# Stage 1: numbering of the shared PSUM bank uses and placement of the residual step

A Trainium2 kernel in raw Bass, reviewed for correctness before it was run.

## The reference

~~~python
import numpy as np
import jax
import jax.numpy as jnp
def _softmax(x, axis=-1):
    return jax.nn.softmax(x, axis=axis)
def _gelu(x):
    return jax.nn.gelu(x, approximate=True)
def _silu(x):
    return jax.nn.silu(x)
def _sigmoid(x):
    return jax.nn.sigmoid(x)
def _layernorm(x, axis=-1, eps=1e-05):
    m = jnp.mean(x, axis=axis, keepdims=True)
    v = jnp.var(x, axis=axis, keepdims=True)
    return (x - m) / jnp.sqrt(v + eps)
def _scatter_add(tgt, idx, src, axis=0):
    return tgt.at[idx].add(src)
def _segment_sum(src, seg, n):
    return jax.ops.segment_sum(src, seg, n)
kernel_name = 'mk_seq_postln_d1_jaxref_r4_e660eb'
def setup_inputs(seed: int=0):
    np.random.seed(seed)
    _w = jnp.asarray
    def _L0_attn_setup():
        import jax, jax.numpy as jnp
        import numpy as np
        import math
        EPS = 1e-05
        K = 4
        N = 16
        def _causal_depthwise_conv(x, w, b):
            c = x.shape[-1]
            y = jax.lax.conv_general_dilated(x, w, window_strides=(1,), padding=[(K - 1, 0)], dimension_numbers=('NWC', 'WIO', 'NWC'), feature_group_count=c)
            return y + b
        key = jax.random.key(seed)
        b, l, d = (1, 512, 256)
        di = 2 * d
        dt_rank = math.ceil(d / 16)
        ks = jax.random.split(key, 8)
        s = 0.02
        return {'x': jax.random.normal(ks[0], (b, l, d), jnp.float32), 'norm_scale': jnp.ones((d,), jnp.float32), 'w_in': jax.random.normal(ks[1], (d, 4 * d), jnp.float32) * s, 'conv_w': jax.random.normal(ks[2], (K, 1, di), jnp.float32) * 0.2, 'conv_b': jnp.zeros((di,), jnp.float32), 'A_log': jax.random.normal(ks[3], (di, N), jnp.float32) * 0.5, 'D': jax.random.normal(ks[4], (di,), jnp.float32) * 0.1, 'w_xproj': jax.random.normal(ks[5], (di, dt_rank + 2 * N), jnp.float32) * s, 'w_dt': jax.random.normal(ks[6], (dt_rank, di), jnp.float32) * s, 'b_dt': jnp.zeros((di,), jnp.float32), 'w_out': jax.random.normal(ks[7], (di, d), jnp.float32) * s}
    _L0_attn_in = _L0_attn_setup()
    def _L0_ffn_setup():
        import jax, jax.numpy as jnp
        import numpy as np
        D, H, O, E, TOPK = (256, 1024, 256, 8, 2)
        B, S = (4, 256)
        key = jax.random.key(seed)
        ks = jax.random.split(key, 12)
        std = 0.02
        return {'hidden_states': jax.random.normal(ks[0], (B, S, D), dtype=jnp.float32), 'norm_weight': jnp.ones((D,), dtype=jnp.float32), 'router_w': jax.random.normal(ks[1], (E, D), dtype=jnp.float32) * std, 'sw1': jax.random.normal(ks[2], (D, H), dtype=jnp.float32) * (1.0 / np.sqrt(D)), 'sb1': jnp.zeros((H,), dtype=jnp.float32), 'sw2': jax.random.normal(ks[3], (H, O), dtype=jnp.float32) * (1.0 / np.sqrt(H)), 'sb2': jnp.zeros((O,), dtype=jnp.float32), 'ew1': jax.random.normal(ks[4], (E, D, H), dtype=jnp.float32) * (1.0 / np.sqrt(D)), 'eb1': jnp.zeros((E, H), dtype=jnp.float32), 'ew2': jax.random.normal(ks[5], (E, H, O), dtype=jnp.float32) * (1.0 / np.sqrt(H)), 'eb2': jnp.zeros((E, O), dtype=jnp.float32)}
    _L0_ffn_in = _L0_ffn_setup()
    _d = {'L0_attn_x': _L0_attn_in['x'], 'L0_attn_norm_scale': _L0_attn_in['norm_scale'], 'L0_attn_w_in': _L0_attn_in['w_in'], 'L0_attn_conv_w': _L0_attn_in['conv_w'], 'L0_attn_conv_b': _L0_attn_in['conv_b'], 'L0_attn_A_log': _L0_attn_in['A_log'], 'L0_attn_D': _L0_attn_in['D'], 'L0_attn_w_xproj': _L0_attn_in['w_xproj'], 'L0_attn_w_dt': _L0_attn_in['w_dt'], 'L0_attn_b_dt': _L0_attn_in['b_dt'], 'L0_attn_w_out': _L0_attn_in['w_out'], 'L0_ffn_norm_weight': _L0_ffn_in['norm_weight'], 'L0_ffn_router_w': _L0_ffn_in['router_w'], 'L0_ffn_sw1': _L0_ffn_in['sw1'], 'L0_ffn_sb1': _L0_ffn_in['sb1'], 'L0_ffn_sw2': _L0_ffn_in['sw2'], 'L0_ffn_sb2': _L0_ffn_in['sb2'], 'L0_ffn_ew1': _L0_ffn_in['ew1'], 'L0_ffn_eb1': _L0_ffn_in['eb1'], 'L0_ffn_ew2': _L0_ffn_in['ew2'], 'L0_ffn_eb2': _L0_ffn_in['eb2']}
    _x0 = _d['L0_attn_x']
    _d['L0_attn_x'] = jax.random.normal(jax.random.fold_in(jax.random.key(seed), 1), (4, 1024, 256), dtype=_x0.dtype)
    del _x0
    return _d
def reference(L0_attn_x, L0_attn_norm_scale, L0_attn_w_in, L0_attn_conv_w, L0_attn_conv_b, L0_attn_A_log, L0_attn_D, L0_attn_w_xproj, L0_attn_w_dt, L0_attn_b_dt, L0_attn_w_out, L0_ffn_norm_weight, L0_ffn_router_w, L0_ffn_sw1, L0_ffn_sb1, L0_ffn_sw2, L0_ffn_sb2, L0_ffn_ew1, L0_ffn_eb1, L0_ffn_ew2, L0_ffn_eb2):
    def _L0_attn_ref(x, norm_scale, w_in, conv_w, conv_b, A_log, D, w_xproj, w_dt, b_dt, w_out):
        import jax, jax.numpy as jnp
        import numpy as np
        import math
        EPS = 1e-05
        K = 4
        N = 16
        def _causal_depthwise_conv(x, w, b):
            c = x.shape[-1]
            y = jax.lax.conv_general_dilated(x, w, window_strides=(1,), padding=[(K - 1, 0)], dimension_numbers=('NWC', 'WIO', 'NWC'), feature_group_count=c)
            return y + b
        dt_rank = w_dt.shape[0]
        h = x * jax.lax.rsqrt(jnp.mean(x * x, axis=-1, keepdims=True) + EPS) * norm_scale
        h = h @ w_in
        xs, res = jnp.split(h, 2, axis=-1)
        res = jax.nn.silu(res)
        xs = jax.nn.silu(_causal_depthwise_conv(xs, conv_w, conv_b))
        proj = xs @ w_xproj
        delta, B, C = jnp.split(proj, [dt_rank, dt_rank + N], axis=-1)
        delta = jax.nn.softplus(delta @ w_dt + b_dt)
        A = -jnp.exp(A_log)
        deltaA = jnp.exp(delta[..., None] * A)
        deltaBx = (delta * xs)[..., None] * B[:, :, None, :]
        def combine(e_i, e_j):
            a_i, b_i = e_i
            a_j, b_j = e_j
            return (a_i * a_j, a_j * b_i + b_j)
        _, ys = jax.lax.associative_scan(combine, (deltaA, deltaBx), axis=1)
        y = jnp.einsum('blcn,bln->blc', ys, C)
        out = (y + xs * D) * res
        return x + out @ w_out
    def _L0_ffn_ref(hidden_states, norm_weight, router_w, sw1, sb1, sw2, sb2, ew1, eb1, ew2, eb2):
        import jax, jax.numpy as jnp
        import numpy as np
        D, H, O, E, TOPK = (256, 1024, 256, 8, 2)
        B, S = (4, 256)
        b, s, d = hidden_states.shape
        var = jnp.mean(jnp.square(hidden_states), axis=-1, keepdims=True)
        normed = hidden_states * jax.lax.rsqrt(var + 1e-08) * norm_weight
        shared = jnp.maximum(normed @ sw1 + sb1, 0.0) @ sw2 + sb2
        flat = normed.reshape(-1, d)
        T = flat.shape[0]
        probs = jax.nn.sigmoid(flat @ router_w.T)
        scores, idx = jax.lax.top_k(probs, TOPK)
        w = scores / (jnp.sum(scores, axis=-1, keepdims=True) + 1e-06)
        comb = jnp.zeros((T, E), dtype=flat.dtype)
        comb = comb.at[jnp.arange(T)[:, None], idx].add(w)
        h = jnp.maximum(jnp.einsum('td,edh->teh', flat, ew1) + eb1[None, :, :], 0.0)
        eo = jnp.einsum('teh,eho->teo', h, ew2) + eb2[None, :, :]
        routed = jnp.einsum('teo,te->to', eo, comb)
        return shared + routed.reshape(b, s, -1)
    x = L0_attn_x
    x = _layernorm(x + _L0_attn_ref(x, L0_attn_norm_scale, L0_attn_w_in, L0_attn_conv_w, L0_attn_conv_b, L0_attn_A_log, L0_attn_D, L0_attn_w_xproj, L0_attn_w_dt, L0_attn_b_dt, L0_attn_w_out), axis=-1)
    x = _layernorm(x + _L0_ffn_ref(x, L0_ffn_norm_weight, L0_ffn_router_w, L0_ffn_sw1, L0_ffn_sb1, L0_ffn_sw2, L0_ffn_sb2, L0_ffn_ew1, L0_ffn_eb1, L0_ffn_ew2, L0_ffn_eb2), axis=-1)
    return x
_drawn_inputs = setup_inputs
def setup_inputs(seed=0):
    import zlib
    import numpy as np
    out = dict(_drawn_inputs(seed))
    spreads = {'L0_attn_norm_scale': (1.0, 0.6),
     'L0_attn_conv_b': (0.0, 0.8),
     'L0_attn_b_dt': (0.0, 0.8),
     'L0_ffn_norm_weight': (1.0, 0.2),
     'L0_ffn_sb1': (0.0, 0.1),
     'L0_ffn_sb2': (0.0, 0.1),
     'L0_ffn_eb1': (0.0, 0.1),
     'L0_ffn_eb2': (0.0, 0.1)}
    factors = {'L0_attn_w_in': 8.0,
     'L0_attn_conv_w': 8.0,
     'L0_attn_A_log': 8.0,
     'L0_attn_D': 8.0,
     'L0_attn_w_xproj': 8.0,
     'L0_attn_w_dt': 8.0,
     'L0_attn_w_out': 8.0}
    for name, (base, spread) in spreads.items():
        noise = np.random.default_rng([zlib.crc32(name.encode()), seed]).standard_normal(out[name].shape)
        drawn = base * np.exp(spread * noise) if base else spread * noise
        out[name] = jnp.asarray(drawn.astype(out[name].dtype))
    for name, factor in factors.items():
        out[name] = (out[name] * factor).astype(out[name].dtype)
    return out
~~~

## The kernel before

This version deadlocked:

~~~text
DeadlockException: Deadlock detected!
simulate(): machine quiescent with 28 timeline(s) still parked — deadlock:
  core 0 I-134: parked on SemWait { wait: SyncWait { sync_type: semaphore, id: 130, ant_name: Some("y_acc"), wait_mode: sem_ge_imm, wait_value: Some(17), wait_reg: None }, receive_overhead_ns: 35 }
  core 0 I-136: parked on DeviceAcquire { device: Engine { engine: Pool, component: WAIT_STAGE }, role: OTHER, parts: DeviceParts { mask: 65535, mode: 0 } }
  core 0 I-1574: parked on SemWait { wait: SyncWait { sync_type: semaphore, id: 108, ant_name: Some("p_full"), wait_mode: sem_ge_imm, wait_value: Some(41), wait_reg: None }, receive_overhead_ns: 8 }
  core 0 I-1576: parked on DeviceAcquire { device: Engine { engine: Activation, component: WAIT_STAGE }, role: OTHER, parts: DeviceParts { mask: 65535, mode: 0 } }
  core 0 I-1578: parked on DeviceAcquire { device: Engine { engine: Activation, component: WAIT_STAGE }, role: OTHER, parts: DeviceParts { mask: 65535, mode: 0 } }
  core 0 I-1580: parked on DeviceAcquire { device: Engine { engine: Activation, component: WAIT_STAGE }, role: OTHER, parts: DeviceParts { mask: 65535, mode: 0 } }
  core 0 I-1582: parked on DeviceAcquire { device: Engine { engine: Activation, component: WAIT_STAGE }, role: OTHER, parts: DeviceParts { mask: 65535, mode: 0 } }
  core 0 I-1584: parked on DeviceAcquire { device: Engine { engine: Activation, component: WAIT_STAGE }, role: OTHER, parts: DeviceParts { mask: 65535, mode: 0 } }
[cut]
~~~

Parts that the change does not touch are left out, as marked.

~~~python
from contextlib import ExitStack
import concourse.bass as bass
from concourse import mybir
ALU = mybir.AluOpType
ACT = mybir.ActivationFunctionType
F32 = mybir.dt.float32
I32 = mybir.dt.int32
U32 = mybir.dt.uint32
AX_X = mybir.AxisListType.X
ds = bass.ds
P = 128
TC = 512
NSUB = TC // P
class Chain:
    def __init__(self, eng, sem):
        self.eng, self.sem, self.before, self.n = eng, sem, 0, 0
    def start(self, before):
        self.before, self.n = before, 0
    def done(self, instruction):
        instruction.then_inc(self.sem, 1)
        self.n += 1
        return self
    def wait(self):
        self.eng.wait_ge(self.sem, self.before + self.n)
def build(nc, x, norm_scale, w_in, conv_w, conv_b, A_log, D_skip, w_xproj, w_dt, b_dt, w_out,
          norm_weight, router_w, sw1, sb1, sw2, sb2, ew1, eb1, ew2, eb2, out):
    NB, L, D = x.shape
    T = NB * L
    NT = T // TC
    HALVES = L // TC
    NSUBS = T // P
    DI = w_in.shape[1] // 2
    CH = DI // P
    N = A_log.shape[1]
    R = w_dt.shape[0]
    K = conv_w.shape[0]
    DC = D // P
    E, H = eb1.shape
    HC = H // P
    O = ew2.shape[2]
    TOPK = 2
    MC = 2 * CH
    assert HALVES == 2 and D == O
    REGION = T + P
    NBLK = (TOPK * T + E * (P - 1)) // P
    NBLK += NBLK % 2
    SPARE = NBLK - TOPK * T // P
    ROWS = E * REGION + SPARE * P
    xt = x.rearrange("b l d -> (b l) d")
    ot = out.rearrange("b l d -> (b l) d")
    bc_dram = nc.dram_tensor("bc_dram", [2, 2 * N, TC], F32).ap()
    rows_dram = nc.dram_tensor("rows_dram", [ROWS, D], F32).ap()
    eo_dram = nc.dram_tensor("eo_dram", [NBLK * P, O], F32).ap()
# ... lines 54 to 66 left out
    with ExitStack() as whole:
        def sem(name):
            return whole.enter_context(nc.semaphore(name))
        def alloc(ctx):
            return lambda name, shape, dt=F32: ctx.enter_context(nc.sbuf_tensor(name, shape, dt))
# ... lines 72 to 83 left out
        psY = whole.enter_context(nc.psum_tensor("psY", [P, CH, TC], F32))
        psA = whole.enter_context(nc.psum_tensor("psA", [P, 2, TC], F32))
        psP = whole.enter_context(nc.psum_tensor("psP", [P, 2, TC], F32))
        def vec(name, i=0):
            a = vec_at[name] + i
            return vecs[:, a:a + 1]
        stage1 = ExitStack()
        sb = alloc(stage1)
# ... lines 92 to 110 left out
        NX = 3
        X = sb("X", [P, NX, CH, TC])
        NBC = 3
# ... lines 114 to 126 left out
        NH = 2
# ... lines 128 to 184 left out
        xr_ready = sem("xr_ready")
        p_full = sem("p_full")
        p_free = [sem(f"p_free{i}") for i in range(2)]
        xraw_ready = sem("xraw_ready")
        bcw_done = sem("bcw_done")
# ... lines 190 to 212 left out
        v_ready = sem("v_ready")
        sq_ready = sem("sq_ready")
        x2_ready = sem("x2_ready")
        ss_ready = sem("ss_ready")
        nrm_ready = sem("nrm_ready")
        d_link = sem("d_link")
        tr_full = sem("tr_full")
        nT_ready = sem("nT_ready")
        logit_full = sem("logit_full")
        prob_ready = sem("prob_ready")
        sel_ready = sem("sel_ready")
        pos_full = sem("pos_full")
        slots_ready = sem("slots_ready")
        scattered = sem("scattered")
        h_full = sem("h_full")
        relu_done = sem("relu_done")
        o_done = sem("o_done")
        acc_done = sem("acc_done")
        table_ready = sem("table_ready")
        zeroed = sem("zeroed")
        s_eb2 = sem("s_eb2")
        xb_here = [sem(f"xb_here{i}") for i in range(2)]
        T_done = sem("T_done")
        nTb_ready = sem("nTb_ready")
        A_done = sem("A_done")
        hs_ready = sem("hs_ready")
        HT_done = sem("HT_done")
        hb_ready = sem("hb_ready")
        hr_ready = sem("hr_ready")
        B_done = sem("B_done")
        eo_ready = sem("eo_ready")
        eo_out = [sem(f"eo_out{i}") for i in range(2)]
        slots4_ready = sem("slots4_ready")
        gathered = [sem(f"gathered{i}") for i in range(2)]
        v4_ready = sem("v4_ready")
        sq4_ready = sem("sq4_ready")
        f_link = sem("f_link")
        fin_ready = sem("fin_ready")
        out_done = [sem(f"out_done{i}") for i in range(2)]
        block = whole.enter_context(nc.Block())
        ORDER = ([("T", d) for d in range(DC)] + [("I", m) for m in range(CH)] + [("C", c) for c in range(CH)]
                 + [("I", CH), ("X", 0)] + [("D", c) for c in range(CH)]
                 + [("I", m) for m in range(CH + 1, MC)] + [("O", 0), ("O", 1)])
        USES = len(ORDER)
        assert USES % 2 == 1
        def place(half, use):
            return (half + (use[0] == "O")) * USES + ORDER.index(use)
        def skipped(b, half, use):
            return 0 if isinstance(b, int) and b == 0 and half == 0 and use[0] != "O" else 1
        def bank_of(half, use):
            return place(half, use) % 2
        def uses_before(b, half, use):
            return b * USES + (place(half, use) // 2 - skipped(b, half, use))
        def tile_count(b, half, per, add=0):
            return b * (2 * per) + (half * per + add)
        def pwait(eng, b, half, use):
            eng.wait_ge(p_full, b * (2 * USES) + (place(half, use) + 1 - 2 * skipped(b, half, use)))
            return psP[:, bank_of(half, use), :]
        def evacuated(eng, b, half, *uses):
            for use in uses:
                eng.wait_ge(p_free[bank_of(half, use)], uses_before(b, half, use) + 1)
        def following(b, half):
            return (b, 1) if half == 0 else (b + 1, 0)
        def previous(b, half):
            return (b, 0) if half == 1 else (b - 1, 1)
        def settled(eng):
            eng.sem_inc(s_passed, 1)
        def after(eng, sem, count):
            if not isinstance(count, int) or count > 0:
                eng.wait_ge(sem, count)
        def stage1_over(eng):
            for i in range(2):
                eng.wait_ge(p_free[i], NT * USES // 2)
        def stage3_over(eng):
            for i in range(2):
                eng.wait_ge(eo_out[i], 16 * (NBLK // 2))
        LINKS2 = 31
        LINKS4 = 17
        W1_DMAS = len(vec_parts) + 5
        SETUP = 3 + K * CH + CH + 1
        UBC = [len(range(i, N, NBC)) for i in range(NBC)]
        @block.gpsimd
        def _(pool):
            nc.gpsimd.memset(ident[:], 0.0).then_inc(s_const, 1)
            nc.gpsimd.memset(tri[:], 1.0).then_inc(s_const, 1)
            nc.gpsimd.memset(ones[:], 1.0).then_inc(s_const, 1)
            pool.wait_ge(s_const, 3)
            nc.gpsimd.affine_select(out=ident[:], in_=ident[:], compare_op=ALU.not_equal, fill=1.0, base=0,
                                    pattern=[[-1, P]], channel_multiplier=1).then_inc(s_const, 1)
            nc.gpsimd.affine_select(out=tri[:], in_=tri[:], compare_op=ALU.is_gt, fill=0.0, base=0,
                                    pattern=[[1, P]], channel_multiplier=-1).then_inc(s_const, 1)
            def correct(b, half):
                pool.wait_ge(t1_ready, tile_count(b, half, 1, 1))
                pool.wait_ge(l_ready, tile_count(b, half, 1, 1))
                nc.gpsimd.tensor_tensor(spe[:], spe[:], delta[:, half], ALU.subtract).then_inc(sp_link, 1)
            def softplus_sum(b, half):
                pool.wait_ge(sp_link, tile_count(b, half, 1, 1))
                pool.wait_ge(r_ready, tile_count(b, half, 1, 1))
                nc.gpsimd.tensor_tensor(delta[:, half], spr[:], spe[:], ALU.add).then_inc(delta_ready, 1)
            def input_scale(b, half):
                pool.wait_ge(delta_ready, tile_count(b, half, 1, 1))
                nc.gpsimd.tensor_tensor(u[:, half], delta[:, half], xs[:], ALU.mult).then_inc(u_ready, 1)
            def input_step(b, half, n):
                if n == 0:
                    pool.wait_ge(u_ready, tile_count(b, half, 1, 1))
                pool.wait_ge(bc_here[n % NBC], tile_count(b, half, 16 * UBC[n % NBC], 16 * (n // NBC + 1)))
                after(pool, y_acc, tile_count(b, half, N, n - NX + 1 if n >= NX else 0))
                nc.gpsimd.tensor_tensor(X[:, n % NX], u[:, half],
                                        bc[:, n % NBC, 0:1, :].broadcast_to([P, CH, TC]),
                                        ALU.mult).then_inc(bx_ready, 1)
            def period(b, half, first=False, last=False):
                for n in range(N):
                    input_step(b, half, n)
                if not last:
                    for stage in (correct, softplus_sum, input_scale):
                        stage(*following(b, half))
            for stage in (correct, softplus_sum, input_scale):
                stage(0, 0)
            period(0, 0, first=True)
            period(0, 1)
            with pool.Fori(1, NB - 1) as b:
                for half in range(HALVES):
                    period(b, half)
            period(NB - 1, 0)
            period(NB - 1, 1, last=True)
            stage1_over(pool)
            nc.gpsimd.memset(lower[:], 1.0).then_inc(s_c2, 1)
# ... lines 340 to 373 left out
            one_pass(0)
            with pool.Fori(1, NB) as b:
                one_pass(b)
        @block.sync
        def _(sp):
            sp.dma_start(xall[:], xt.rearrange("(t p) d -> p t d", p=P)).then_inc(s_x, 16)
            for name, src, n in vec_parts:
                sp.dma_start(vrows[vec_at[name]:vec_at[name] + n, :], src).then_inc(s_w1, 16)
            sp.dma_start(A_s[:], A_log.rearrange("(c p) n -> p c n", p=P)).then_inc(s_w1, 16)
            sp.dma_start(w_in_s[:], w_in.rearrange("(c p) n -> p c n", p=P)).then_inc(s_w1, 16)
# ... lines 384 to 389 left out
            def load_bc(b, half, n):
                after(sp, hc_ready, tile_count(b, half, N, n - NBC + 1 if n >= NBC else 0))
                src = bc_dram[half].rearrange("(w n) t -> n w t", w=2)[n:n + 1]
                sp.dma_start(bc[:, n % NBC], src.broadcast_to([P, 2, TC])).then_inc(bc_here[n % NBC], 16)
            def period(b, half, first=False, last=False):
                sp.wait_ge(bcw_done, tile_count(b, half, 16, 16))
                for n in range(N):
                    load_bc(b, half, n)
                    if n == 10 and not last:
                        store_bc(*following(b, half))
            store_bc(0, 0)
            period(0, 0, first=True)
            period(0, 1)
            with sp.Fori(1, NB - 1) as b:
                for half in range(HALVES):
                    period(b, half)
            period(NB - 1, 0)
            period(NB - 1, 1, last=True)
            stage1_over(sp)
            sp.dma_start(rw[:], router_w).then_inc(s_w2, 16)
# ... lines 410 to 424 left out
            sp.dma_start(eb2_s[:], eb2.rearrange("(a e) n -> a e n", a=1).broadcast_to([P, E, O])).then_inc(s_eb2, 16)
            def load_block(i, par):
                row = sp.value_load(block_row[0:1, ds(i, 1)], min_val=0, max_val=ROWS - P)
                sp.dma_start(xb[:, par, :], rows_dram[ds(row, P), :]).then_inc(xb_here[par], 16)
            def store_block(i, par):
                sp.wait_ge(eo_ready, i + 1)
                sp.dma_start(eo_dram[ds(i * P, P), :], eo[:, par, :]).then_inc(eo_out[par], 16)
            for i in range(2):
                load_block(i, i)
            def one_pass(t):
                for par in range(2):
                    sp.wait_ge(T_done, t * 2 + (par + 1))
                    load_block(t * 2 + (par + 2), par)
                    store_block(t * 2 + par, par)
            one_pass(0)
            with sp.Fori(1, NBLK // 2 - 1) as t:
                one_pass(t)
            for par in range(2):
                store_block(NBLK - 2 + par, par)
            def one_pass(b):
                for half in range(HALVES):
                    sp.wait_ge(fin_ready, b * HALVES + (half + 1))
                    sp.dma_start(ot.rearrange("(t p) d -> p t d", p=P)[:, ds(b * (HALVES * NSUB) + half * NSUB, NSUB), :],
                                 fin[:, half]).then_inc(out_done[half], 16)
            one_pass(0)
            with sp.Fori(1, NB) as b:
                one_pass(b)
            for half in range(HALVES):
                sp.wait_ge(out_done[half], 16 * NB)
        @block.scalar
        def _(act):
            act.wait_ge(s_x, 16)
            for t in range(NSUBS):
                ins = nc.scalar.activation(spe[:, 0, 0:D], xall[:, t, :], ACT.Square,
                                           accum_out=rstd1[:, t:t + 1]).then_inc(s_ssq, 1)
                act.wait_ge(s_ssq, t + 1)
            act.wait_ge(s_setup, 1)
            nc.scalar.activation(rstd1[:], rstd1[:], ACT.Sqrt).then_inc(s_ssq, 1)
            act.wait_ge(s_w1, W1_DMAS * 16)
            nc.scalar.activation(A_s[:], A_s[:], ACT.Exp).then_inc(s_ssq, 1)
            act.wait_ge(s_vecT, 1)
            nc.scalar.activation(vecs[:], psP[:, 0, 0:NV], ACT.Copy).then_inc(s_vecs, 1)
            act.wait_ge(s_vecs, 1)
            def read(b, half, use, out_, func, rows=P, **kw):
                src = pwait(act, b, half, use)[0:rows, :]
                nc.scalar.activation(out_, src, func, **kw).then_inc(p_free[bank_of(half, use)], 1)
            def read_rows(b, half, d):
                read(b, half, ("T", d), xnT[:, d, :], ACT.Copy, scale=vec("norm_scale", d))
            def read_in(b, half, m):
                if m < CH:
                    read(b, half, ("I", m), xraw[:, half, m, K - 1:], ACT.Copy)
                else:
                    read(b, half, ("I", m), res[:, half, m - CH, :], ACT.Copy)
            def halo(b, half):
                if half == 1:
                    evacuated(act, b, 1, ("I", CH - 2), ("I", CH - 1))
                    nc.scalar.activation(xraw[:, 1, :, 0:K - 1], xraw[:, 0, :, TC:TC + K - 1],
                                         ACT.Copy).then_inc(xraw_ready, 1)
            def read_conv(b, half, c):
                if c == 0:
                    after(act, u_ready, tile_count(b, half, 1, 0))
                read(b, half, ("C", c), xs[:, c, :], ACT.Identity, bias=vec("conv_b", c))
            def silu_xs(b, half):
                evacuated(act, b, half, ("C", CH - 2), ("C", CH - 1))
                nc.scalar.activation(xs[:], xs[:], ACT.Silu).then_inc(xs_ready, 1)
            def silu_gate(b, half):
                evacuated(act, b, half, ("I", MC - 2), ("I", MC - 1))
                nc.scalar.activation(res[:, half], res[:, half], ACT.Silu).then_inc(res_ready, 1)
            def read_proj(b, half):
                read(b, half, ("X", 0), proj[:], ACT.Copy, rows=R + 2 * N)
            def read_dt(b, half, c):
                src = pwait(act, b, half, ("D", c))
                nc.scalar.activation(spe[:, c, :], src, ACT.Abs, bias=vec("b_dt", c))
                read(b, half, ("D", c), spr[:, c, :], ACT.Relu, bias=vec("b_dt", c))
            def exp_ln(b, half):
                evacuated(act, b, half, ("D", CH - 2), ("D", CH - 1))
                nc.scalar.activation(spe[:], spe[:], ACT.Exp, scale=-1.0).then_inc(e_ready, 1)
                act.wait_ge(e_ready, tile_count(b, half, 1, 1))
                nc.scalar.activation(u[:, half], spe[:], ACT.Ln, bias=1.0).then_inc(l_ready, 1)
            ACT_PARTS = {(1, 1): [(read_rows, 0)], (1, 3): [(read_rows, 1)],
                         (2, 1): [(read_in, 0)], (2, 3): [(read_in, 1)],
                         (3, 1): [(read_in, 2)], (3, 3): [(read_in, 3), (halo,)],
                         (4, 3): [(read_conv, 0)], (5, 3): [(read_conv, 1)], (6, 3): [(read_conv, 2)],
                         (7, 3): [(read_conv, 3), (silu_xs,)],
                         (8, 3): [(read_in, 4)],
                         (9, 3): [(read_proj,)],
                         (10, 1): [(read_dt, 0)], (10, 3): [(read_dt, 1)],
                         (11, 1): [(read_dt, 2)], (11, 3): [(read_dt, 3), (exp_ln,)],
                         (12, 3): [(read_in, 5)], (13, 3): [(read_in, 6)],
                         (14, 3): [(read_in, 7), (silu_gate,)]}
            def prep_part(at, b, half):
                for part, *which in ACT_PARTS.get(at, ()):
                    part(b, half, *which)
            def decay(b, half, n, c):
                if n == 0 and c == 0:
                    act.wait_ge(delta_ready, tile_count(b, half, 1, 1))
                v = n * CH + c
                after(act, scan_done, tile_count(b, half, N * CH, v - 1 if v >= 2 else 0))
                nc.scalar.activation(psA[:, c % 2, :], delta[:, half, c, :], ACT.Exp,
                                     scale=A_s[:, c, n:n + 1]).then_inc(dA_ready, 1)
            def period(b, half, first=False, last=False):
                for n in range(N):
                    for c in range(CH):
                        decay(b, half, n, c)
                        if not last:
                            prep_part((n, c), *following(b, half))
            for at in sorted(ACT_PARTS):
                prep_part(at, 0, 0)
            period(0, 0, first=True)
            period(0, 1)
            with act.Fori(1, NB - 1) as b:
                for half in range(HALVES):
                    period(b, half)
            period(NB - 1, 0)
            period(NB - 1, 1, last=True)
            stage1_over(act)
            act.wait_ge(rwT_full, 1)
            nc.scalar.activation(rwT[:], psA[:, 0, 0:DC * E].rearrange("p (c e) -> p c e", c=DC),
                                 ACT.Copy).then_inc(rwT_ready, 1)
            def one_pass(k):
# ... lines 545 to 560 left out
                for m in range(HC):
                    act.wait_ge(h_full, k * HC + (m + 1))
                    after(act, o_done, k * HC + max(m - 1, 0))
                    nc.scalar.activation(hT2[:, m % NH, :], psP[:, m % 2, :], ACT.Relu,
                                         bias=vec("sb1", m)).then_inc(relu_done, 1)
            one_pass(0)
            with act.Fori(1, NT) as k:
                one_pass(k)
            def scale_rows(i, par):
                act.wait_ge(T_done, i + 1)
                for d in range(DC):
                    ins = nc.scalar.activation(nTb[:, par, d, :], psP[:, 0, d * P:(d + 1) * P], ACT.Copy,
                                               scale=vec("norm_weight", d))
                ins.then_inc(nTb_ready, 1)
# ... lines 575 to 592 left out
            one_pass(0)
            with act.Fori(1, NB) as b:
                one_pass(b)
        @block.vector
        def _(dve):
# ... lines 598 to 615 left out
                    ins = nc.vector.tensor_scalar(xr[:, s, :], xall[:, k * NSUB + s, :],
                                                  rstd1[:, ds(k * NSUB + s, 1)], None, ALU.mult)
                ins.then_inc(xr_ready, 1)
            def one_plus_e(b, half):
                dve.wait_ge(e_ready, tile_count(b, half, 1, 1))
                nc.vector.tensor_scalar(delta[:, half], spe[:], 1.0, -1.0, ALU.add, ALU.add).then_inc(t1_ready, 1)
            def relu_plus_ln(b, half):
                dve.wait_ge(l_ready, tile_count(b, half, 1, 1))
                nc.vector.tensor_tensor(spr[:], spr[:], u[:, half], ALU.add).then_inc(r_ready, 1)
            def scan(b, half, n, c):
                dve.wait_ge(dA_ready, tile_count(b, half, N * CH, n * CH + c + 1))
                start = carry[:, c, n:n + 1] if half else 0.0
                nc.vector.tensor_tensor_scan(X[:, n % NX, c, :], psA[:, c % 2, :], X[:, n % NX, c, :], start,
                                             ALU.mult, ALU.add).then_inc(scan_done, 1)
            def keep_state(b, half, n):
                dve.wait_ge(scan_done, tile_count(b, half, N * CH, (n + 1) * CH))
                nc.vector.tensor_copy(carry[:, :, n:n + 1], X[:, n % NX, :, TC - 1:TC]).then_inc(carry_done, 1)
            def output_step(b, half, n):
                dve.wait_ge(scan_done, tile_count(b, half, N * CH, (n + 1) * CH))
                if half == 0:
                    dve.wait_ge(carry_done, b * N + (n + 1))
                nc.vector.tensor_tensor(X[:, n % NX], X[:, n % NX],
                                        bc[:, n % NBC, 1:2, :].broadcast_to([P, CH, TC]),
                                        ALU.mult).then_inc(hc_ready, 1)
            def step(b, half, n):
                dve.wait_ge(bx_ready, tile_count(b, half, N, n + 1))
                if half and n == 0:
                    dve.wait_ge(carry_done, b * N + N)
                for c in range(CH):
                    scan(b, half, n, c)
                    if c == 0 and n and half == 0:
                        keep_state(b, half, n - 1)
                    if c == 1 and n:
                        output_step(b, half, n - 1)
            def gate(b, half):
                dve.wait_ge(y_acc, tile_count(b, half, N, N))
                dve.wait_ge(res_ready, tile_count(b, half, 1, 1))
                nc.vector.tensor_tensor(res[:, half], psY[:], res[:, half], ALU.mult).then_inc(z_done, 1)
            def residual(b, half):
                k = b * HALVES + half
                for j in range(2):
                    src = pwait(dve, b, half, ("O", j)).rearrange("p (s d) -> p s d", s=2)
                    rows = xall[:, ds(k * NSUB + 2 * j, 2), :]
                    nc.vector.scalar_tensor_tensor(out=rows, in0=rows, scalar=2.0, in1=src,
                                                   op0=ALU.mult, op1=ALU.add).then_inc(
                        p_free[bank_of(half, ("O", j))], 1)
            def period(b, half, first=False, last=False):
                if not last:
                    norm_rows(*following(b, half), before=(b, half))
                for n in range(N):
                    step(b, half, n)
                    if n == 2 and not first:
                        residual(*previous(b, half))
                    if n == 12 and not last:
                        one_plus_e(*following(b, half))
                    if n == 13 and not last:
                        relu_plus_ln(*following(b, half))
                if half == 0:
                    keep_state(b, half, N - 1)
                output_step(b, half, N - 1)
                gate(b, half)
            norm_rows(0, 0)
            one_plus_e(0, 0)
            relu_plus_ln(0, 0)
            period(0, 0, first=True)
            period(0, 1)
            with dve.Fori(1, NB - 1) as b:
                for half in range(HALVES):
                    period(b, half)
            period(NB - 1, 0)
            period(NB - 1, 1, last=True)
            residual(NB - 1, 1)
            stage1_over(dve)
            dve.wait_ge(s_c2, 6)
            dve.wait_ge(s_w2, 4 * 16)
            link = Chain(dve, d_link)
            def tile2(k):
                rows = xall[:, ds(k * NSUB, NSUB), :]
                def row(s):
                    return xall[:, k * NSUB + s, :]
                settled(dve)
                for s in range(NSUB):
                    ins = nc.vector.bn_stats(out=st6[:, s, :], in_=row(s))
                link.done(ins).wait()
                settled(dve)
                for s in range(NSUB):
                    ins = nc.vector.bn_aggr(out=mv[:, s, :], in_=st6[:, s, :])
                link.done(ins).wait()
                nc.vector.tensor_scalar(sc[:, 0, :], mv[:, :, 1], 1e-5, None, ALU.add).then_inc(v_ready, 1)
                dve.wait_ge(sq_ready, k * 2 + 1)
                link.done(nc.vector.reciprocal(sc[:, 2, :], sc[:, 1, :])).wait()
                for s in range(NSUB):
                    ins = nc.vector.tensor_scalar(row(s), row(s), mv[:, s, 0:1], sc[:, 2, s:s + 1],
                                                  ALU.subtract, ALU.mult)
                ins.then_inc(x2_ready, 1)
                dve.wait_ge(ss_ready, k * NSUB + NSUB)
                nc.vector.tensor_scalar(sc[:, 4, :], sc[:, 3, :], 1.0 / D, 1e-8, ALU.mult, ALU.add).then_inc(v_ready, 1)
# ... lines 713 to 811 left out
            def add_b2(i, par, turn, e):
                dve.wait_ge(B_done, i + 1)
                after(dve, eo_out[par], turn * 16)
                nc.vector.tensor_tensor(eo[:, par, :], psP[:, 1, 0:O], eb2_s[:, e, :], ALU.add).then_inc(eo_ready, 1)
            def block3(i, par, turn, last=False):
                e = dve.value_load(block_exp[0:1, ds(i, 1)], min_val=0, max_val=E - 1)
                add_b1(i, par, e)
                if not last:
                    copy_h(i + 1, 1 - par)
                add_b2(i, par, turn, e)
# ... lines 822 to 836 left out
                dve.wait_ge(gathered[half], b * (16 * TOPK * NSUB) + 16 * TOPK * NSUB)
                for j in range(TOPK):
                    for s in range(NSUB):
                        link4.done(nc.vector.scalar_tensor_tensor(
                            out=xall[:, t0 + s, :], in0=gat[:, half, s, j, :], scalar=wts[:, j, ds(t0 + s, 1)],
                            in1=xall[:, t0 + s, :], op0=ALU.mult, op1=ALU.add))
                    link4.wait()
                settled(dve)
                for s in range(NSUB):
                    link4.done(nc.vector.bn_stats(out=st6f[:, half, s, :], in_=xall[:, t0 + s, :]))
                link4.wait()
                settled(dve)
                for s in range(NSUB):
                    link4.done(nc.vector.bn_aggr(out=mvf[:, half, s, :], in_=st6f[:, half, s, :]))
                link4.wait()
                nc.vector.tensor_scalar(scf[:, half, 0, :], mvf[:, half, :, 1], 1e-5, None, ALU.add).then_inc(v4_ready, 1)
                dve.wait_ge(sq4_ready, b * HALVES + (half + 1))
                link4.done(nc.vector.reciprocal(scf[:, half, 1, :], scf[:, half, 1, :])).wait()
                after(dve, out_done[half], b * 16)
                for s in range(NSUB):
                    ins = nc.vector.tensor_scalar(fin[:, half, s, :], xall[:, t0 + s, :], mvf[:, half, s, 0:1],
                                                  scf[:, half, 1, s:s + 1], ALU.subtract, ALU.mult)
                ins.then_inc(fin_ready, 1)
            link4 = Chain(dve, f_link)
            for half in range(HALVES):
                hand_slots(0, half)
            def one_pass(b):
                link4.start(b * (HALVES * LINKS4))
                for half in range(HALVES):
                    tile4(b, half)
                    hand_slots(b + 1, half)
                assert link4.n == HALVES * LINKS4, link4.n
            one_pass(0)
            with dve.Fori(1, NB - 1) as b:
                one_pass(b)
            link4.start((NB - 1) * (HALVES * LINKS4))
            for half in range(HALVES):
                tile4(NB - 1, half)
        @block.tensor
        def _(pe):
            pe.wait_ge(s_const, 5)
            pe.wait_ge(s_w1, W1_DMAS * 16)
            nc.tensor.transpose(psP[0:P, 0, 0:NV], vrows[0:NV, :], ident[0:NV, 0:NV]).then_inc(s_vecT, 1)
            pe.wait_ge(s_setup, SETUP)
            def fill(b, half, use):
                i = bank_of(half, use)
                after(pe, p_free[i], uses_before(b, half, use))
                return psP[:, i, :]
            def transposes(b, half, d):
                pe.wait_ge(xr_ready, tile_count(b, half, 1, 1))
                dst = fill(b, half, ("T", d))
                for s in range(NSUB):
                    ins = nc.tensor.transpose(dst[:, s * P:(s + 1) * P], xr[:, s, d * P:(d + 1) * P], ident[:])
                ins.then_inc(p_full, 1)
            def in_proj(b, half, m):
                dst = fill(b, half, ("I", m))
                if m == 0:
                    evacuated(pe, b, half, ("T", 0), ("T", 1))
                for d in range(DC):
                    ins = nc.tensor.matmul(dst, w_in_s[:, d, m * P:(m + 1) * P], xnT[:, d, :],
                                           start=(d == 0), stop=(d == DC - 1))
                ins.then_inc(p_full, 1)
            def conv(b, half, c):
                dst = fill(b, half, ("C", c))
                if c == 0:
                    evacuated(pe, b, half, ("I", CH - 2), ("I", CH - 1))
                if half == 1 and c == 0:
                    pe.wait_ge(xraw_ready, b + 1)
                for j in range(K):
                    ins = nc.tensor.matmul(dst, convd[:, j * CH + c, :], xraw[:, half, c, j:j + TC],
                                           start=(j == 0), stop=(j == K - 1))
                ins.then_inc(p_full, 1)
            def x_proj(b, half):
                dst = fill(b, half, ("X", 0))
                pe.wait_ge(xs_ready, tile_count(b, half, 1, 1))
                for c in range(CH):
                    ins = nc.tensor.matmul(dst[0:R + 2 * N, :], w_xp_s[:, c, :], xs[:, c, :],
                                           start=(c == 0), stop=(c == CH - 1))
                ins.then_inc(p_full, 1)
            def dt_proj(b, half, c):
                dst = fill(b, half, ("D", c))
                if c == 0:
                    evacuated(pe, b, half, ("X", 0))
                nc.tensor.matmul(dst, w_dt_s[:, c * P:(c + 1) * P], proj[0:R, :],
                                 start=True, stop=True).then_inc(p_full, 1)
            PE_PARTS = {0: [(transposes, 0), (transposes, 1)], 1: [(in_proj, 0), (in_proj, 1)],
                        2: [(in_proj, 2), (in_proj, 3)], 3: [(conv, 0)], 4: [(conv, 1)], 5: [(conv, 2)],
                        6: [(conv, 3)], 7: [(in_proj, 4)], 8: [(x_proj,)], 9: [(dt_proj, 0), (dt_proj, 1)],
                        10: [(dt_proj, 2), (dt_proj, 3)], 11: [(in_proj, 5)], 12: [(in_proj, 6)],
                        13: [(in_proj, 7)]}
            def prep_part(n, b, half):
# ... lines 928 to 939 left out
            def out_proj(b, half):
                pe.wait_ge(z_done, tile_count(b, half, 1, 1))
                for j in range(2):
                    dst = fill(b, half, ("O", j))
                    for i in range(2):
                        s = 2 * j + i
                        for c in range(CH):
                            ins = nc.tensor.matmul(dst[:, i * D:(i + 1) * D], res[:, half, c, s * P:(s + 1) * P],
                                                   w_out_s[:, c, :], start=(c == 0), stop=(c == CH - 1))
                    ins.then_inc(p_full, 1)
            def period(b, half, first=False, last=False):
                skip(b, half)
                if not first:
                    out_proj(*previous(b, half))
                for n in range(N):
                    if not last:
                        prep_part(n, *following(b, half))
                    add_state(b, half, n)
            for n in sorted(PE_PARTS):
                prep_part(n, 0, 0)
            period(0, 0, first=True)
            period(0, 1)
            with pe.Fori(1, NB - 1) as b:
                for half in range(HALVES):
                    period(b, half)
            period(NB - 1, 0)
            period(NB - 1, 1, last=True)
            out_proj(NB - 1, 1)
            stage1_over(pe)
            pe.wait_ge(s_w2, 4 * 16)
# ... lines 970 to 973 left out
            def up(k, m):
                after(pe, relu_done, k * HC + max(m - 1, 0))
                for d in range(DC):
                    ins = nc.tensor.matmul(psP[:, m % 2, :], sw1_s[:, d, m * P:(m + 1) * P], nT[:, d, :],
                                           start=(d == 0), stop=(d == DC - 1))
                ins.then_inc(h_full, 1)
# ... lines 980 to 1018 left out
            def rows_T(i, par, turn):
                pe.wait_ge(xb_here[par], turn * 16 + 16)
                after(pe, nTb_ready, i)
                for d in range(DC):
                    ins = nc.tensor.transpose(psP[:, 0, d * P:(d + 1) * P], xb[:, par, d * P:(d + 1) * P], ident[:])
                ins.then_inc(T_done, 1)
            def expert_up(i, par):
# ... lines 1026 to 1040 left out
            def expert_down(i, par):
# ... lines 1042 to 1044 left out
                for m in range(HC):
                    ins = nc.tensor.matmul(psP[:, 1, 0:O], hT[:, par, m, :], ew2_s[:, e, m, :],
                                           start=(m == 0), stop=(m == HC - 1))
                ins.then_inc(B_done, 1)
# ... lines 1049 to 1066 left out
_INS = ['x', 'norm_scale', 'w_in', 'conv_w', 'conv_b', 'A_log', 'D', 'w_xproj', 'w_dt', 'b_dt', 'w_out']
_FFN = ['norm_weight', 'router_w', 'sw1', 'sb1', 'sw2', 'sb2', 'ew1', 'eb1', 'ew2', 'eb2']
def kernel(**inputs):
# ... lines 1070 to 1075 left out
    for name in ['L0_attn_' + n for n in _INS] + ['L0_ffn_' + n for n in _FFN]:
        a = _np.ascontiguousarray(inputs[name])
        arrays[f"in_{name}_dram"] = a
        args.append(nc.dram_tensor(f"in_{name}_dram", a.shape, _mybir.dt.from_np(a.dtype), kind="ExternalInput").ap())
    shape = inputs['L0_attn_x'].shape
    args.append(nc.dram_tensor("out_0_dram", shape, _mybir.dt.float32, kind="ExternalOutput").ap())
    build(nc, *args)
    r = _run(nc, [arrays], core_ids=[0])
    return r.results[0]["out_0_dram"]
~~~

## The change

Stage 1 passes every matmul result other than the state sum through two alternating PSUM banks, counted by `p_full` and `p_free`. The change makes the use number depend on the batch, so that the output projection of the last half-tile, which has no following preparation, takes the next free position. It also has the vector engine add the previous half-tile's projection into `xall` right after state 0 instead of after state 2. The two banks are then handed back before the next half-tile's transposes need them.

~~~diff
--- before.py
+++ after.py
@@ -254,24 +254,28 @@
                  + [("I", CH), ("X", 0)] + [("D", c) for c in range(CH)]
                  + [("I", m) for m in range(CH + 1, MC)] + [("O", 0), ("O", 1)])
         USES = len(ORDER)
         assert USES % 2 == 1
-        def place(half, use):
-            return (half + (use[0] == "O")) * USES + ORDER.index(use)
+        def place(b, half, use):
+            if use[0] != "O":
+                return half * USES + ORDER.index(use)
+            if isinstance(b, int) and (b, half) == (NB - 1, 1):
+                return half * USES + ORDER.index(use) + 2
+            return (half + 1) * USES + ORDER.index(use)
         def skipped(b, half, use):
             return 0 if isinstance(b, int) and b == 0 and half == 0 and use[0] != "O" else 1
-        def bank_of(half, use):
-            return place(half, use) % 2
+        def bank_of(b, half, use):
+            return place(b, half, use) % 2
         def uses_before(b, half, use):
-            return b * USES + (place(half, use) // 2 - skipped(b, half, use))
+            return b * USES + (place(b, half, use) // 2 - skipped(b, half, use))
         def tile_count(b, half, per, add=0):
             return b * (2 * per) + (half * per + add)
         def pwait(eng, b, half, use):
-            eng.wait_ge(p_full, b * (2 * USES) + (place(half, use) + 1 - 2 * skipped(b, half, use)))
-            return psP[:, bank_of(half, use), :]
+            eng.wait_ge(p_full, b * (2 * USES) + (place(b, half, use) + 1 - 2 * skipped(b, half, use)))
+            return psP[:, bank_of(b, half, use), :]
         def evacuated(eng, b, half, *uses):
             for use in uses:
-                eng.wait_ge(p_free[bank_of(half, use)], uses_before(b, half, use) + 1)
+                eng.wait_ge(p_free[bank_of(b, half, use)], uses_before(b, half, use) + 1)
         def following(b, half):
             return (b, 1) if half == 0 else (b + 1, 0)
         def previous(b, half):
             return (b, 0) if half == 1 else (b - 1, 1)
@@ -466,9 +470,9 @@
             nc.scalar.activation(vecs[:], psP[:, 0, 0:NV], ACT.Copy).then_inc(s_vecs, 1)
             act.wait_ge(s_vecs, 1)
             def read(b, half, use, out_, func, rows=P, **kw):
                 src = pwait(act, b, half, use)[0:rows, :]
-                nc.scalar.activation(out_, src, func, **kw).then_inc(p_free[bank_of(half, use)], 1)
+                nc.scalar.activation(out_, src, func, **kw).then_inc(p_free[bank_of(b, half, use)], 1)
             def read_rows(b, half, d):
                 read(b, half, ("T", d), xnT[:, d, :], ACT.Copy, scale=vec("norm_scale", d))
             def read_in(b, half, m):
                 if m < CH:
@@ -657,15 +661,15 @@
                     src = pwait(dve, b, half, ("O", j)).rearrange("p (s d) -> p s d", s=2)
                     rows = xall[:, ds(k * NSUB + 2 * j, 2), :]
                     nc.vector.scalar_tensor_tensor(out=rows, in0=rows, scalar=2.0, in1=src,
                                                    op0=ALU.mult, op1=ALU.add).then_inc(
-                        p_free[bank_of(half, ("O", j))], 1)
+                        p_free[bank_of(b, half, ("O", j))], 1)
             def period(b, half, first=False, last=False):
                 if not last:
                     norm_rows(*following(b, half), before=(b, half))
                 for n in range(N):
                     step(b, half, n)
-                    if n == 2 and not first:
+                    if n == 0 and not first:
                         residual(*previous(b, half))
                     if n == 12 and not last:
                         one_plus_e(*following(b, half))
                     if n == 13 and not last:
@@ -878,9 +882,9 @@
             pe.wait_ge(s_w1, W1_DMAS * 16)
             nc.tensor.transpose(psP[0:P, 0, 0:NV], vrows[0:NV, :], ident[0:NV, 0:NV]).then_inc(s_vecT, 1)
             pe.wait_ge(s_setup, SETUP)
             def fill(b, half, use):
-                i = bank_of(half, use)
+                i = bank_of(b, half, use)
                 after(pe, p_free[i], uses_before(b, half, use))
                 return psP[:, i, :]
             def transposes(b, half, d):
                 pe.wait_ge(xr_ready, tile_count(b, half, 1, 1))
~~~

## The check

The check is the build for the chip, then a run in the instruction-level simulator with its race detector on. The run must end, and the outputs must be finite and agree with the reference within bounds. The ways it can end:

A. it passes
B. a data race: two accesses to the same memory (SBUF, PSUM or DRAM) that nothing orders, a PSUM bank conflict among them
C. a semaphore race: a wait that different increments can meet, or an increment or clear that is not ordered with a wait and can change what the wait sees
D. deadlock or hang: instructions wait on each other for ever, whether the build finds the cycle, the simulator stops, or the run times out
E. NaN or inf turns up in an output or on the way
F. wrong values: finite, but they differ from the reference by more than the check allows
G. a read of memory that was never written or still holds another tile's data, or an access out of bounds
H. the build refuses the kernel: no space, an operand or instruction that the hardware rules do not allow, or a check of the builder such as low-precision accumulation
I. the chip stops the program with an error

## The review, before the run

Sizes: NB=4, CH=4, N=16, DC=2, MC=8. `ORDER` therefore has 21 entries, with T at 0-1, I6 and I7 at 17-18, and O at 19-20.

**Old cycle.** In period (0,1) the scalar engine, after decay (1,1), waits for T0 of (1,0) through `p_full` ≥ 41. That transpose waits in `fill` for `p_free[0]` ≥ 20, which is the release of O0 of (0,0). The release came only after `step(…, 2)`, whose scans need decays that the scalar engine had not reached.

With `if n == 0 and not first`, the residual needs only decays (0,0)-(0,3), which precede any `ACT_PARTS` entry. It also needs `out_proj(previous)`. That needs `z_done` from the gate ending the previous period, plus I6 and I7 of the current half-tile, evacuated at (13,3) and (14,3) of that period. The cycle is gone.

**Rest of a period.**
- T0 and T1 follow the residual, and the scalar engine reads them at (1,1) and (1,3).
- `add_state(0)` needs `output_step(0)`, issued in step 1 after scan c=1. That needs decay (1,1), which precedes `read_rows`.
- `in_proj` 0 waits for (1,3), `conv` 0 for (3,3), `x_proj` for (7,3), `dt_proj` 0 for (9,3) and `in_proj` 7 for (12,3). Each scalar read needs a PE result from the same or an earlier n, issued before that n's `add_state`.
- Pool's `input_step(n)` needs `add_state(n-3)`, and the SP load needs `output_step(n-3)`. Neither closes a loop.

**Counts.** The real position is b·42 + place − 2·skipped.

| Use | Positions |
|---|---|
| P(0,0) | 0-18 |
| P(0,1) | 19-37 |
| O(0,0) | 38-39 |
| P(1,0) | 40-58 |
| O(0,1) | 59-60 |
| P(3,1) | 145-163 |
| O(3,0) | 164-165 |

O(3,1) now has place 42 and 43, so positions 166-167, banks 0 and 1, with 83 earlier uses of each bank. The old formula gave 185-186, a second hang at the tail. The total is 168 uses, 84 per bank, which matches `NT * USES // 2` in `stage1_over`.

**Loop trips.** Loop values are not `int`, so they take the general branch. They cover b=1 and 2 only, and `b-1` or `b+1` never asks for O(3,1) symbolically. At b=1, `residual(b-1, 1)` waits for `p_full` 60 and 61. `period(NB-1, …)` and the final calls pass integers, so producer and consumer pick the same branch.

**Semaphore ownership.** Both scalar and vector engines increment `p_free`. Position p+2 cannot be filled before position p is released, so increments on one bank are causally ordered. Only PE increments `p_full`.

**Data hazards of the move.** `residual` writes `xall` rows of the previous half-tile, while `norm_rows` reads those of the next. `res[:, half]` is refilled at (8,3), after a `p_full` count that follows `out_proj` on PE. The three slots of `X` and `bc`, and the two of `psA`, keep waits that cover all their readers.

**PSUM accumulation.** Both halves of an O bank use `start=(c == 0)`. The Trainium skill's "PSUM — Partial Sum Buffer" page says such a start clears the written bits across the bank, not the data. The first group is already complete, so its sum survives.

**Numerics.** `scalar=2.0` matches x + (x + out). The Exp/Ln softplus with its rounding correction is sound and unchanged.

**Handover.** `stage1_over` waits on the last residual, which follows all scans and PE reads, so reuse of `psA`, `psP` and stage 1 SBUF is ordered. Stage 3 counts agree: NBLK=72, 36 stores per buffer. `LINKS4`=17 matches 8+4+4+1.

**Least trusted place.** The failing run never reached the stage 1 loop or stages 2 to 4, and parts of those are not shown. An unshown caller of `bank_of` with the old signature would break the build. The visible stages 2 to 4 show nothing wrong.

Chances: A 70%, B 6%, C 4%, D 8%, E 2%, F 5%, G 2%, H 2%, I 1%.

Forecast: A

## The result

The version passed the check.

## Why

**The residual's place in the vector engine's stream.** The earlier run decides this. Its scalar engine parked on `p_full` with `wait_value: Some(41)`. The only scalar wait with that value is T0 of half-tile (1,0): 42 + 0 + 1 − 2 = 41, reached in `period(0, 1)`.

In code order there:
- The scalar engine issues decay (1,1), then reads T0, then issues decay (1,2).
- The tensor engine runs `prep_part(0, …)` with that transpose, then `add_state` 0.
- The vector engine ran steps 0, 1 and 2, then `residual`.

The scalar engine waits for the tensor engine's T0. T0 waits in `after(pe, p_free[i], uses_before(b, half, use))` for 20 releases of bank 0, the twentieth being O0 of (0,0). That release is in `residual`, behind scan (1,2), which needs decay (1,2). The cycle closes. Pool's printed wait for `y_acc` 17 fits: it is the first `add_state` of that period, which T0 blocks. The tensor and vector waits are not among the printed lines and come from the code.

With `if n == 0 and not first:` the residual needs only decays (0,0) to (0,3). The earliest entry of `ACT_PARTS` is `(1, 1)`, so none of them stands behind a scalar wait on the banks in that period. The projection itself comes from `out_proj(*previous(b, half))`, which stands ahead of that period's preparation on the tensor engine. It waits on `z_done`, given by the gate of the previous period, and in `fill` on the releases of I6 and I7, which the scalar engine also gives in the previous period. Writing `n == 1` would hang again, because step 1 needs decay (1,2) (not run).

**The number of the last projection.** `return half * USES + ORDER.index(use) + 2` gives O(3,1) places 42 and 43. The fills wait for 63 + 21 − 1 = 83 releases, and the reads for `p_full` 167 and 168. The total is 168 uses, 84 per bank, which is what `eng.wait_ge(p_free[i], NT * USES // 2)` asks. The old place 61 asked for 63 + 30 − 1 = 92 releases of bank 1, where only 83 come. That second hang is not run, since the old program stopped earlier.

**Loop values.** The test `isinstance(b, int) and (b, half) == (NB - 1, 1)` keeps the special case out of the loop. Had it matched O(1,1), handled in trip b=2, the vector engine would wait for 42 + 42 + 1 − 2 = 83. The true position is 101, count 102, so the wait would pass early and the read would be unordered (not run).

**Agreement between engines.** `fill`, `pwait`, `read` and `residual` all take the bank from `bank_of(b, half, use)`. Leaving `pwait` on the old place would make the vector engine wait for 186 of 168 (not run).

**Data moved in time.** `residual` in period k updates `xall` rows of half-tile k−1; `norm_rows` reads those of k+1, on the same engine. The stage 2 reads of `xall` that are printed, in `tile2`, come after `stage1_over(dve)`, whose count includes the last residual.

**What is not settled.** No run has only one of the two changes. The need for the earlier residual follows from the old hang, because the renumbering leaves every use involved there unchanged. The need for the new number follows from counting alone. Stages 2 to 4 are shown to work by this run as a whole; parts of their code are left out.

## On a chip

The pass does not show the result on a chip. The sharing of the `psP` banks rests on semaphore waits in the code, and on one engine's instructions finishing in order where only the last of a group carries the increment. It does not rest on timing, so the code shown gives no reason for it to behave differently there. No chip run is shown.

## The review in hindsight

The review was right. The deciding step was the re-trace of the old cycle at the new position: the residual "needs only decays (0,0)-(0,3), which precede any `ACT_PARTS` entry". It first tied the printed count 41 to T0 of (1,0) and to the release of O0 of (0,0), so the new order was tested against the real hang.

The second useful step was numbering the uses, which run from 0 to 167, at the start and at the end of stage 1. That showed that the last projection now fits 84 releases per bank, and that the old formula held another hang which the failing run had not reached. It also separated the loop's symbolic batch values from the integer calls, where two engines could have disagreed.

The remaining doubt was placed on left-out code and on stages not yet exercised, which was fair. No real flaw stands out.

## What to carry to other kernels

When a deadlock is repaired by moving a release earlier in an engine's stream, list what still stands ahead of it on that engine and check that none of it depends on the waiter. A first hang can hide a second one, so count the shared semaphores to the end of the program, above all at the last trip, where a stage has no successor. When positions in a shared bank come from a formula with special cases, check that producer, consumer and release all use it and that each use takes the same branch on every engine, whether its index there is a loop value or a constant.
